# A change to a kernel

A Trainium2 kernel in Tile for eight cores. Each change is traced through the code before it is run; then its result is given, and at the end why.

## The inputs

From the reference program:

~~~python
kernel_name = 'mk_xattn_ffn_d1_seqx_r4_246e97'
~~~

The reference program's inputs, by name, type and shape, before any split over the cores:

~~~text
x: bfloat16 [2, 1024, 256]
ctx_1024: bfloat16 [2, 77, 256]
L0_xattn_Wq: bfloat16 [256, 256]
L0_xattn_bq: bfloat16 [256]
L0_xattn_Wk: bfloat16 [256, 256]
L0_xattn_bk: bfloat16 [256]
L0_ffn_Wr: bfloat16 [256, 8]
L0_ffn_W1: bfloat16 [8, 256, 1024]
L0_ffn_b1: bfloat16 [8, 1024]
L0_ffn_W2: bfloat16 [8, 1024, 256]
L0_ffn_b2: bfloat16 [8, 256]
~~~

## The kernel

This version passes the check below.

~~~python
from concourse import mybir
import concourse.bass as bass
from concourse.libnrt import PhysicalAddress, logical_to_physical_core_id
from concourse.replica_groups import get_dma_mask_from_physical
BF = mybir.dt.bfloat16
F32 = mybir.dt.float32
I16 = mybir.dt.int16
I32 = mybir.dt.int32
U32 = mybir.dt.uint32
PE_, ACT_, DVE_ = mybir.EngineType.PE, mybir.EngineType.Activation, mybir.EngineType.DVE
ALU = mybir.AluOpType
ACTF = mybir.ActivationFunctionType
AX = mybir.AxisListType
NC8 = ("core_a", "core_b", "hbm")
L = 77
C = 96
E = 8
def input_shard_spec():
    return {"x": (None, NC8, None)}
def kernel(tc, ins, outs):
    nc = tc.nc
    x, ctx = ins["x"], ins["ctx_1024"]
    Wq, bq, Wk, bk = (ins["L0_xattn_" + n] for n in ("Wq", "bq", "Wk", "bk"))
    Wr, W1, b1, W2, b2 = (ins["L0_ffn_" + n] for n in ("Wr", "W1", "b1", "W2", "b2"))
    out = outs[0]
    V, S, G, T = nc.vector, nc.scalar, nc.gpsimd, nc.tensor
    groups = [list(range(8))]
    with (
        tc.sbuf_pool(name="sb", bufs=1) as sb,
        tc.psum_pool(name="psy", bufs=1) as psy,
        tc.psum_pool(name="ps", bufs=6) as ps,
    ):
        cnt = [0]
        def sbt(shape, dt, name):
            return sb.tile(shape, dt, name=name)
        def pst(shape, dt=F32):
            cnt[0] += 1
            return ps.tile(shape, dt, tag="ps", name=f"ps{cnt[0]}")
        def scopy(o, i):
            S.activation(o, i, ACTF.Copy)
        ms = tc.manual_schedule()
        ms.__enter__()
        xt = sbt([128, 2, 256], BF, "xt")
        ct = sbt([L, 2, 256], BF, "ct")
        wq = sbt([128, 2, 256], BF, "wq")
        wk = sbt([128, 2, 256], BF, "wk")
        wr = sbt([128, 2, 8], BF, "wr")
        rqk = sbt([4, 128], BF, "rqk")
        rb1 = sbt([64, 128], BF, "rb1")
        b2r = sbt([8, 256], BF, "b2r")
        w1 = sbt([128, E, 2, 1024], BF, "w1")
        w2 = sbt([128, E, 8, 256], BF, "w2")
        S.preload_act_table_set("natural_log_exp_and_others")
        nc.sync.dma_start(out=xt[:], in_=x.rearrange("b t d -> t b d"))
        nc.scalar.dma_start(out=wk[:], in_=Wk.rearrange("(k p) d -> p k d", p=128))
        nc.sync.dma_start(out=wq[:], in_=Wq.rearrange("(k p) d -> p k d", p=128))
        nc.scalar.dma_start(out=ct[:], in_=ctx.rearrange("b t d -> t b d"))
        nc.sync.dma_start(out=rqk[0:2, :], in_=bq.rearrange("(k p) -> k p", p=128))
        nc.scalar.dma_start(out=rqk[2:4, :], in_=bk.rearrange("(k p) -> k p", p=128))
        for e in range(E):
            nc.sync.dma_start(out=w1[:, e], in_=W1[e].rearrange("(k p) f -> p k f", p=128))
            nc.sync.dma_start(out=w2[:, e], in_=W2[e].rearrange("(k p) d -> p k d", p=128))
            if e == 1:
                nc.sync.dma_start(out=b2r[:], in_=b2[:, :])
        pid = nc.sync.partition_id()
        ident = sbt([128, 128], BF, "ident")
        ones = sbt([128, 128], BF, "ones")
        zeros = sbt([128, 128], BF, "zeros")
        pw = sbt([128, 2], F32, "pw")
        mean_w = sbt([128, 128], BF, "mean_w")
        eights = sbt([128, 128], BF, "eights")
        w8f = sbt([128, 8], F32, "w8f")
        w8r = sbt([1, 8], BF, "w8r")
        upper8 = sbt([128, 128], BF, "upper8")
        slot = sbt([128, E, C], I16, "slot")
        slotc = sbt([128, E], F32, "slotc")
        wrc = sbt([128, 2, 8], F32, "wrc")
        wrh = sbt([128, 2, 2, 9], BF, "wrh")
        V.memset(ones[:], 1.0)
        V.memset(zeros[:], 0.0)
        V.memset(pw[:], 1e-5)
        V.memset(mean_w[:], 1.0 / 256)
        V.memset(eights[:], 8.0)
        V.memset(wrh[:, 0, :, 8:9], -1.0 / 256)
        V.memset(wrh[:, 1, :, 8:9], 0.0)
        G.affine_select(out=ident[:], in_=ones[:], compare_op=ALU.is_equal, fill=0.0,
                        base=0, pattern=[[-1, 128]], channel_multiplier=1)
        nc.gpsimd.dma_start(out=wr[:], in_=Wr.rearrange("(k p) e -> p k e", p=128))
        nc.gpsimd.dma_start(out=rb1[:], in_=b1.rearrange("e (k p) -> (e k) p", p=128))
        G.iota(w8f[:], pattern=[[-1, 8]], base=8, channel_multiplier=0,
               allow_small_or_imprecise_dtypes=True)
        G.tensor_copy(w8r[:], w8f[0:1, :])
        G.affine_select(out=upper8[:], in_=eights[:], compare_op=ALU.is_gt, fill=0.0,
                        base=0, pattern=[[1, 128]], channel_multiplier=-1)
        def warm(n):
            pw_ = pst([128, 64])
            for _ in range(n):
                T.matmul(pw_[:], ones[:], ones[:, 0:64], start=True, stop=True)
        fall = [sbt([128, 8, 256], BF, f"fall{b}") for b in range(2)]
        st = sbt([128, 2, 6], F32, "st")
        mv = sbt([128, 2, 2], F32, "mv")
        ve = sbt([128, 2], F32, "ve")
        r1 = sbt([128, 2], F32, "r1")
        xn = sbt([128, 2, 256], BF, "xn")
        xT = sbt([128, 2, 2, 128], BF, "xT")
        A = sbt([128, 2, 256], BF, "A")
        ctxT = sbt([128, 2, 2, L], BF, "ctxT")
        bqk = sbt([128, 4], BF, "bqk")
        b1c = sbt([128, 64], BF, "b1c")
        uv = sbt([128, 4], F32, "uv")
        vb = sbt([128, 2, 128], BF, "vb")
        M = sbt([128, 2, 2, L], BF, "M")
        xnT = sbt([128, 2, 2, 128], BF, "xnT")
        warm(36)
        for b in range(2):
            V.bn_stats(st[:, b], xt[:, b])
        for b in range(2):
            V.bn_aggr(mv[:, b], st[:, b])
        S.activation(ve[:], mv[:, :, 1], ACTF.Ln, bias=pw[:, 0:1])
        S.activation(r1[:], ve[:], ACTF.Exp, scale=-0.5)
        px = pst([128, 2, 2, 128], BF)
        for b in range(2):
            for k in range(2):
                T.transpose(px[:, b, k, :], xt[:, b, k * 128:(k + 1) * 128], ident[:])
        for b in range(2):
            V.tensor_scalar(xn[:, b], xt[:, b], mv[:, b, 0:1], r1[:, b:b + 1], ALU.subtract, ALU.mult)
        scopy(xT[:], px[:])
        warm(10)
        pas = [None, None]
        for m in (1, 0):
            pas[m] = pst([128, 256])
            for k in range(2):
                T.matmul(pas[m][:], wk[:, k, m * 128:(m + 1) * 128], wq[:, k, :], start=(k == 0), stop=(k == 1))
        V.tensor_scalar(A[:, 1, :], pas[1][:], 1.0 / 32, None, ALU.mult)
        S.activation(A[:, 0, :], pas[0][:], ACTF.Copy, scale=1.0 / 32)
        pr = pst([128, 4], BF)
        T.transpose(pr[:], rqk[:], ident[:4, :4])
        pc = pst([128, 2, 2, L + 1], BF)
        for k in range(2):
            for b in range(2):
                T.transpose(pc[:, k, b, 0:L], ct[:, b, k * 128:(k + 1) * 128], ident[:L, :L])
        pwr = pst([128, 8])
        for k in range(2):
            T.matmul(pwr[:], mean_w[:], wr[:, k, :], start=(k == 0), stop=(k == 1))
        V.tensor_copy(bqk[:], pr[:])
        V.tensor_copy(ctxT[:], pc[:, :, :, 0:L])
        pxn = pst([128, 2, 2, 128], BF)
        for b in range(2):
            for k in range(2):
                T.transpose(pxn[:, b, k, :], xn[:, b, k * 128:(k + 1) * 128], ident[:])
        V.tensor_copy(xnT[:], pxn[:])
        puv = pst([128, 4])
        for m in range(2):
            for k in range(2):
                T.matmul(puv[:, m:m + 1], wk[:, k, m * 128:(m + 1) * 128], bqk[:, k:k + 1], start=(k == 0), stop=(k == 1))
        for m in range(2):
            for k in range(2):
                T.matmul(puv[:, 2 + m:3 + m], wq[:, k, m * 128:(m + 1) * 128], bqk[:, 2 + k:3 + k], start=(k == 0), stop=(k == 1))
        V.tensor_scalar(uv[:], puv[:], 1.0 / 32, None, ALU.mult)
        G.tensor_copy(vb[:], uv[:, 0:2].unsqueeze(2).to_broadcast([128, 2, 128]))
        warm(4)
        pms = [pst([128, 2, L]) for _ in range(2)]
        for m in range(2):
            for k in (1, 0):
                T.matmul(pms[m][:], A[:, k, m * 128:(m + 1) * 128], ctxT[:, k, :, :], start=(k == 1), stop=(k == 0))
        S.activation(M[:, 0], pms[0][:], ACTF.Identity, bias=uv[:, 2:3])
        V.tensor_scalar(M[:, 1], pms[1][:], uv[:, 3:4], None, ALU.add)
        V.tensor_tensor(wrc[:], wr[:], pwr[:].unsqueeze(1).to_broadcast([128, 2, 8]), ALU.subtract)
        V.tensor_copy(wrh[:, 0, :, 0:8], wrc[:])
        V.tensor_tensor(wrh[:, 1, :, 0:8], wrc[:], wrh[:, 0, :, 0:8], ALU.subtract)
        G.iota(slot[:], pattern=[[-1, E], [8, C]], base=8, channel_multiplier=0)
        G.iota(slotc[:], pattern=[[-1, E]], base=8, channel_multiplier=8,
               allow_small_or_imprecise_dtypes=True)
        warm(10)
        psc = pst([128, 2, L])
        for b in range(2):
            for k in range(2):
                T.matmul(psc[:, b], xnT[:, b, k, :], M[:, k, b, :], start=(k == 0), stop=False)
            for k in range(2):
                T.matmul(psc[:, b], vb[:, k, :], ctxT[:, k, b, :], start=False, stop=(k == 1))
        g = sbt([L, 2, 2, 9], BF, "g")
        pg = pst([L, 2, 9])
        for b in range(2):
            for i in range(4):
                k, h_ = i // 2, i % 2
                T.matmul(pg[:, b, :], ctxT[:, k, b, :], wrh[:, h_, k, :], start=(i == 0), stop=(i == 3))
        nmx = sbt([128, 2], F32, "nmx")
        Pe = sbt([128, 2, L], F32, "Pe")
        P = sbt([128, 2, L], BF, "P")
        sm = sbt([128, 2], F32, "sm")
        rs = sbt([128, 2], F32, "rs")
        PT = sbt([L, 2, 128], BF, "PT")
        V.tensor_reduce(nmx[:], psc[:], AX.X, ALU.max, negate=True)
        V.tensor_copy(g[:, 0], pg[:])
        V.tensor_tensor(g[:, 1], pg[:], g[:, 0], ALU.subtract)
        for b in range(2):
            S.activation(Pe[:, b], psc[:, b], ACTF.Exp, bias=nmx[:, b:b + 1], accum_out=sm[:, b:b + 1])
        pys = [psy.tile([128, 256], F32, name=f"py{b}") for b in range(2)]
        for b in range(2):
            T.matmul(pys[b][:], ident[:], xt[:, b], start=True, stop=False, skip_group_check=True)
        plg = pst([128, 2, 9])
        T.matmul(plg[:], zeros[:], ones[:, 0:18], start=True, stop=False, skip_group_check=True)
        for b in range(2):
            for i in range(4):
                k, h_ = i // 2, i % 2
                T.matmul(plg[:, b], xT[:, b, k, :], wrh[:, h_, k, :], start=False, stop=False, skip_group_check=True)
        warm(18)
        V.reciprocal(rs[:], sm[:])
        V.tensor_tensor(P[:], Pe[:], rs[:].unsqueeze(2).to_broadcast([128, 2, L]), ALU.mult)
        ppt = pst([L, 2, 128], BF)
        for b in range(2):
            T.transpose(ppt[:, b], P[:, b], ident[:])
        V.tensor_copy(PT[:], ppt[:])
        warm(6)
        for b in range(2):
            for h_ in range(2):
                T.matmul(plg[:, b], PT[:, b], g[:, h_, b, :], start=False, stop=(h_ == 1), skip_group_check=True)
        for b in range(2):
            T.matmul(pys[b][:], PT[:, b], ct[:, b, :], start=False, stop=False, skip_group_check=True)
        warm(20)
        lm = sbt([128, 2], F32, "lm")
        lmn = sbt([128, 2], F32, "lmn")
        ew = sbt([128, 2, 8], F32, "ew")
        code = sbt([128, 2], F32, "code")
        oh = sbt([128, 2, 8], BF, "oh")
        ohr = sbt([128, 2, 8], F32, "ohr")
        pos = sbt([128, 2], F32, "pos")
        nmu = sbt([128, 2], F32, "nmu")
        mu = sbt([128, 2], F32, "mu")
        nmr = sbt([128, 1], F32, "nmr")
        lg = sbt([128, 2, 8], F32, "lg")
        sq = sbt([128, 256], F32, "sq")
        ssq = sbt([128, 2], F32, "ssq")
        ve2 = sbt([128, 2], F32, "ve2")
        r2 = sbt([128, 2], F32, "r2")
        h = sbt([128, 2, 256], BF, "h")
        nb2 = sbt([128, 2], F32, "nb2")
        el = sbt([128, 2, 8], F32, "el")
        pe = sbt([128, 2], F32, "pe")
        pmx = sbt([128, 2], F32, "pmx")
        ohg = sbt([128, 2, 8], BF, "ohg")
        Sm = sbt([128, 2, E, C], BF, "Sm")
        r8 = sbt([128, 2], F32, "r8")
        dg = sbt([128, 3, 2, 128], BF, "dg")
        posr = sbt([C, 2, 128], F32, "posr")
        gater = sbt([C, 2, 128], F32, "gater")
        V.tensor_copy(nmu[:], plg[:, :, 8])
        V.tensor_reduce(lm[:], plg[:, :, 0:8], AX.X, ALU.max)
        for b in range(2):
            S.activation(sq[:], pys[b][:], ACTF.Square, bias=nmu[:, b:b + 1], accum_out=ssq[:, b:b + 1])
        for b in range(2):
            V.scalar_tensor_tensor(ew[:, b], plg[:, b, 0:8], lm[:, b:b + 1], w8f[:], ALU.is_equal, ALU.mult)
        V.tensor_reduce(code[:], ew[:], AX.X, ALU.max)
        V.tensor_tensor(oh[:], w8f[:].unsqueeze(1).to_broadcast([128, 2, 8]),
                        code[:].unsqueeze(2).to_broadcast([128, 2, 8]), ALU.is_equal)
        V.tensor_scalar(mu[:], nmu[:], -1.0, None, ALU.mult)
        V.tensor_scalar(lmn[:], lm[:], -1.0, None, ALU.mult)
        V.tensor_copy(lg[:], plg[:, :, 0:8])
        S.activation(ve2[:], ssq[:], ACTF.Ln, bias=pw[:, 0:1], scale=1.0 / 256)
        S.activation(r2[:], ve2[:], ACTF.Exp, scale=-0.5)
        prk = pst([128, 2, 8])
        T.matmul(prk[:], zeros[:], ones[:, 0:16], start=True, stop=False, skip_group_check=True)
        for b in range(2):
            T.matmul(prk[:, b], ones[0:1, :], w8r[:], start=False, stop=False, skip_group_check=True)
        T.matmul(prk[:, 1], eights[:], oh[:, 0], start=False, stop=False, skip_group_check=True)
        for b in range(2):
            T.matmul(prk[:, b], upper8[:], oh[:, b], start=False, stop=True, skip_group_check=True)
        warm(16)
        prb = pst([128, 64], BF)
        T.transpose(prb[:], rb1[:], ident[:64, :64])
        pcnt = pst([128, 8])
        for b in range(2):
            T.matmul(pcnt[:], ones[:], oh[:, b], start=(b == 0), stop=(b == 1))
        warm(14)
        for b in range(2):
            V.tensor_tensor_reduce(ohr[:, b], oh[:, b], prk[:, b], 1.0, 0.0, ALU.mult, ALU.add, pos[:, b:b + 1])
        G.tensor_tensor(nmr[:], nmu[:, 1:2], r2[:, 1:2], ALU.mult)
        G.tensor_tensor(nb2[:], lmn[:], r2[:], ALU.mult)
        def build_s(hf):
            for b in range(2):
                V.tensor_scalar(Sm[:, b, hf * 4:hf * 4 + 4], slot[:, hf * 4:hf * 4 + 4], pos[:, b:b + 1], None, ALU.is_equal)
        build_s(0)
        G.tensor_tensor(r8[:], pos[:], code[:], ALU.subtract)
        for b in range(2):
            G.tensor_scalar(dg[:, 0, b], ident[:], r8[:, b:b + 1], None, ALU.mult)
            G.tensor_scalar(dg[:, 1, b], ident[:], code[:, b:b + 1], None, ALU.mult)
        S.activation(h[:, 1], pys[1][:], ACTF.Identity, bias=nmr[:], scale=r2[:, 1:2])
        V.tensor_scalar(h[:, 0], pys[0][:], mu[:, 0:1], r2[:, 0:1], ALU.subtract, ALU.mult)
        build_s(1)
        for b in range(2):
            S.activation(el[:, b], lg[:, b], ACTF.Exp, bias=nb2[:, b:b + 1], scale=r2[:, b:b + 1],
                         accum_out=pe[:, b:b + 1])
        V.tensor_copy(b1c[:], prb[:])
        key = sbt([128, 8], F32, "key")
        m8 = sbt([128, 8], F32, "m8")
        i8 = sbt([128, 8], U32, "i8")
        ef = sbt([128, 2], F32, "ef")
        kB = sbt([128, 1], F32, "kB")
        sel = sbt([128, 1], F32, "sel")
        dif = sbt([128, 1], F32, "dif")
        d2 = sbt([128, 1], F32, "d2")
        mB = sbt([128, 1], F32, "mB")
        ovd = sbt([128, 2], F32, "ovd")
        ovi = sbt([128, 2], I32, "ovi")
        ovn = sbt([128, 2], I32, "ovn")
        hs = sbt([128, 2, E, C], BF, "hs")
        pds = {}
        for hf in range(2):
            for k in range(2):
                pd = pst([128, 4, C])
                pds[hf, k] = pd
                for b in range(2):
                    T.matmul(pd[:], h[:, b, k * 128:(k + 1) * 128], Sm[:, b, hf * 4:hf * 4 + 4, :],
                             start=(b == 0), stop=(b == 1))
        V.tensor_copy(hs[:, 0, 0:4, :], pds[0, 0][:])
        scopy(hs[:, 1, 0:4, :], pds[0, 1][:])
        V.scalar_tensor_tensor(key[:], pcnt[:], 8.0, w8f[:], ALU.mult, ALU.add)
        V.max(m8[:], key[:])
        V.max_index(i8[:], m8[:], key[:])
        G.tensor_copy(ef[:], i8[:, 0:2])
        V.tensor_scalar(kB[:], m8[:, 0:1], float(8 * C), None, ALU.subtract)
        V.tensor_tensor(sel[:], kB[:], m8[:, 1:2], ALU.is_gt)
        V.tensor_tensor(mB[:], kB[:], m8[:, 1:2], ALU.max)
        G.tensor_scalar(ovd[:], ef[:], float(8 * C), None, ALU.subtract)
        G.tensor_tensor(dif[:], ef[:, 0:1], ef[:, 1:2], ALU.subtract)
        G.tensor_scalar(d2[:], dif[:], float(8 * C), sel[:, 0:1], ALU.subtract, ALU.mult)
        G.tensor_scalar(dif[:], dif[:], sel[:, 0:1], None, ALU.mult)
        G.tensor_tensor(ovd[:, 1:2], ovd[:, 1:2], d2[:], ALU.add)
        G.tensor_tensor(ef[:, 1:2], ef[:, 1:2], dif[:], ALU.add)
        G.tensor_copy(ovi[:], ef[:])
        G.tensor_copy(ovn[:, 0:1], m8[:, 0:1])
        G.tensor_copy(ovn[:, 1:2], mB[:])
        STs = sbt([C, E, 2, 128], BF, "STs")
        ohT = sbt([8, 2, 128], BF, "ohT")
        def rows_of(i0, i1, dst, copy):
            pb = pst([C, 2, 128])
            for i in range(i0, i1):
                T.matmul(pb[:], ones[:, 0:C], dg[:, i], start=(i == i0), stop=(i == i1 - 1))
            copy(dst[:], pb[:])
        def build_st(e):
            V.scalar_tensor_tensor(STs[:, e], posr[:], slotc[0:C, e:e + 1], gater[:], ALU.is_equal, ALU.mult)
        def b2_prep():
            po_ = pst([8, 2, 128], BF)
            for b in range(2):
                T.transpose(po_[:, b, :], ohg[:, b], ident[:])
            V.tensor_copy(ohT[:], po_[:])
        def b2_term():
            for b in range(2):
                T.matmul(pys[b][:], ohT[:, b, :], b2r[:], start=False, stop=False, skip_group_check=True)
        gls = {}
        osb = {}
        def mm1(e):
            gl = sb.tile([128, 8, C], BF, tag="gl", bufs=4, name=f"gl{e}")
            gls[e] = gl
            for hf in range(2):
                p1 = pst([128, 4, C])
                for j in range(4):
                    ft = hf * 4 + j
                    for k in range(2):
                        T.matmul(p1[:, j], w1[:, e, k, ft * 128:(ft + 1) * 128], hs[:, k, e, :],
                                 start=(k == 0), stop=(k == 1))
                z = sb.tile([128, 4, C], BF, tag="z", bufs=4, name=f"z{e}{hf}")
                V.tensor_tensor(z[:], p1[:], b1c[:, e * 8 + hf * 4:e * 8 + hf * 4 + 4].unsqueeze(2).to_broadcast([128, 4, C]), ALU.add)
                S.activation(gl[:, hf * 4:hf * 4 + 4], z[:], ACTF.Gelu)
        def mm2(e):
            p2 = pst([C, 256])
            for ft in range(8):
                T.matmul(p2[:], gls[e][:, ft], w2[:, e, ft, :], start=(ft == 0), stop=(ft == 7))
            o = sb.tile([C, 256], BF, tag="o", bufs=4, name=f"o{e}")
            osb[e] = o
            scopy(o[:], p2[:])
        def comb(e):
            for b in range(2):
                T.matmul(pys[b][:], STs[:, e, b, :], osb[e][:], start=False, stop=(e == E - 1),
                         skip_group_check=True)
        mm1(0)
        V.reciprocal(pmx[:], pe[:])
        V.tensor_copy(hs[:, 0, 4:8, :], pds[1, 0][:])
        scopy(hs[:, 1, 4:8, :], pds[1, 1][:])
        mm1(1)
        for b in range(2):
            G.tensor_scalar(ohg[:, b], oh[:, b], pmx[:, b:b + 1], None, ALU.mult)
            G.tensor_scalar(dg[:, 2, b], ident[:], pmx[:, b:b + 1], None, ALU.mult)
        mm1(2)
        mm2(0)
        rows_of(0, 2, posr, V.tensor_copy)
        rows_of(2, 3, gater, V.tensor_copy)
        mm2(1)
        build_st(0)
        mm1(3)
        b2_prep()
        mm2(2)
        build_st(1)
        comb(0)
        for e in range(3, E):
            if e + 1 < E:
                mm1(e + 1)
            build_st(e - 1)
            if e == 5:
                b2_term()
            if e + 1 < E:
                mm2(e)
            comb(e - 2)
        build_st(E - 1)
        p2 = pst([C, 256])
        for ft in range(8):
            T.matmul(p2[:], gls[E - 1][:, ft], w2[:, E - 1, ft, :], start=(ft == 0), stop=(ft == 7))
            if ft == 3:
                comb(E - 2)
        ov_ps = [pst([128, 2, C]), pst([C, 2, 128], BF), pst([128, 4, C]), pst([128, 4, C]), pst([C, 256])]
        def overflow(w):
            e = nc.values_load(ovi[0:1, w:w + 1], engines=[PE_, DVE_], min_val=0, max_val=E - 1,
                               skip_runtime_bounds_check_because="an index from max_index over 8 experts")
            pw_ = sb.tile([128, 2], F32, name=f"ov_pos{w}")
            V.tensor_scalar(pw_[:], pos[:], ovd[:, w:w + 1], None, ALU.add)
            s2 = sb.tile([128, 2, C], BF, name=f"ov_s{w}")
            g2 = sb.tile([128, 2, C], BF, name=f"ov_g{w}")
            for b in range(2):
                V.tensor_scalar(s2[:, b], slot[:, 0], pw_[:, b:b + 1], None, ALU.is_equal)
                V.tensor_scalar(g2[:, b], slot[:, 0], pw_[:, b:b + 1], pmx[:, b:b + 1], ALU.is_equal, ALU.mult)
            b1e = sb.tile([128, 8], BF, name=f"ov_b{w}")
            V.tensor_copy(b1e[:], b1c[:].rearrange("p (e f) -> p e f", e=E)[:, bass.ds(e, 1), :].rearrange("p o f -> p (o f)"))
            pd = ov_ps[0]
            for k in range(2):
                for b in range(2):
                    T.matmul(pd[:, k], h[:, b, k * 128:(k + 1) * 128], s2[:, b], start=(b == 0), stop=(b == 1))
            hs2 = sb.tile([128, 2, C], BF, name=f"ov_h{w}")
            V.tensor_copy(hs2[:], pd[:])
            pt_ = ov_ps[1]
            for b in range(2):
                T.transpose(pt_[:, b, :], g2[:, b], ident[:])
            st2 = sb.tile([C, 2, 128], BF, name=f"ov_st{w}")
            V.tensor_copy(st2[:], pt_[:])
            gl2 = sb.tile([128, 8, C], BF, name=f"ov_gl{w}")
            z2 = sb.tile([128, 8, C], BF, name=f"ov_z{w}")
            for hf in range(2):
                p1 = ov_ps[2 + hf]
                for j in range(4):
                    ft = hf * 4 + j
                    for k in range(2):
                        T.matmul(p1[:, j], w1[:, bass.ds(e, 1), k, ft * 128:(ft + 1) * 128].rearrange("p o f -> p (o f)"),
                                 hs2[:, k], start=(k == 0), stop=(k == 1))
                V.tensor_tensor(z2[:, hf * 4:hf * 4 + 4], p1[:],
                                b1e[:, hf * 4:hf * 4 + 4].unsqueeze(2).to_broadcast([128, 4, C]), ALU.add)
                S.activation(gl2[:, hf * 4:hf * 4 + 4], z2[:, hf * 4:hf * 4 + 4], ACTF.Gelu)
            p2 = ov_ps[4]
            for ft in range(8):
                T.matmul(p2[:], gl2[:, ft], w2[:, bass.ds(e, 1), ft, :].rearrange("p o f -> p (o f)"),
                         start=(ft == 0), stop=(ft == 7))
            o2 = sb.tile([C, 256], BF, name=f"ov_o{w}")
            V.tensor_copy(o2[:], p2[:])
            for b in range(2):
                T.matmul(pys[b][:], st2[:, b, :], o2[:], start=False, stop=True, skip_group_check=True)
        why = "a token count"
        n0 = nc.values_load(ovn[0:1, 0:1], engines=[PE_, ACT_, DVE_], min_val=0, max_val=4095,
                            skip_runtime_bounds_check_because=why)
        with tc.If(n0 > 8 * C + 8):
            overflow(0)
            n1 = nc.values_load(ovn[0:1, 1:2], engines=[PE_, ACT_, DVE_], min_val=0, max_val=4095,
                                skip_runtime_bounds_check_because=why)
            with tc.If(n1 > 8 * C + 8):
                overflow(1)
        osb[E - 1] = sbt([C, 256], BF, "o_last")
        scopy(osb[E - 1][:], p2[:])
        comb(E - 1)
        fins = [sbt([128, 256], BF, f"fin{b}") for b in range(2)]
        V.tensor_copy(fins[0][:], pys[0][:])
        scopy(fins[1][:], pys[1][:])
        ms.__exit__(None, None, None)
        pieces = [(b, slice(q * 64, q * 64 + 64)) for b in range(2) for q in range(2)]
        with tc.collective(replica_groups=groups, shared_outs=[f[:] for f in fall], sems=4) as cc:
            for arm in tc.SwitchCoreId([mybir.EngineType.Pool], n=128):
                rank = arm.logical % 8
                phys = [logical_to_physical_core_id(arm.logical - rank + r, arm.node_id_4) for r in range(8)]
                root = PhysicalAddress.from_phys(phys[0], node_id=arm.pa.node_id)
                for i, (b, q) in enumerate(pieces):
                    cc.remote_dma(
                        fall[b][q, rank], fins[b][q, :], remote_sem=cc.sems[i], pid=root.pnc, routing_id=root.rid,
                        dma_engine_mask=get_dma_mask_from_physical(arm.pa.phys, root.phys))
                if rank == 0:
                    total = sum(get_dma_mask_from_physical(p, root.phys).bit_count() for p in phys)
                    for i, (b, q) in enumerate(pieces):
                        cc.wait_inc(cc.sems[i], total, acquire=[fall[b][q]])
        with tc.If(pid == 0):
            for b, q in pieces:
                nc.sync.dma_start(out=out[b].rearrange("(r t) d -> t r d", t=128)[q], in_=fall[b][q])
~~~

## The check

Each version is built for the chip and then run in the instruction-level simulator with its race detector on. The run must end, and the outputs must be finite and agree with the reference within bounds. A version can fail by a data race, a semaphore race, a deadlock, NaN or inf, wrong values, a read of memory that it has not written, or a refusal by the build. The simulator fills memory that was never written with NaN and refuses most reads of bytes that still belong to an earlier tile. Tile gives a tile its slot at its first write; tiles of one tag take their slots in the order in which the code first writes them, while other ready work may be reordered; a deadlock over slots is found when the kernel is built.

## Change 1, to the kernel above

~~~diff
--- before.py
+++ after.py
@@ -57,11 +57,21 @@
         nc.scalar.dma_start(out=ct[:], in_=ctx.rearrange("b t d -> t b d"))
         nc.sync.dma_start(out=rqk[0:2, :], in_=bq.rearrange("(k p) -> k p", p=128))
         nc.scalar.dma_start(out=rqk[2:4, :], in_=bk.rearrange("(k p) -> k p", p=128))
-        for e in range(E):
+        def load_w1(e):
             nc.sync.dma_start(out=w1[:, e], in_=W1[e].rearrange("(k p) f -> p k f", p=128))
-            nc.sync.dma_start(out=w2[:, e], in_=W2[e].rearrange("(k p) d -> p k d", p=128))
+        def load_w2(e, n=1):
+            for i in range(n):
+                f = slice(i * 8 // n, (i + 1) * 8 // n)
+                nc.sync.dma_start(out=w2[:, e, f], in_=W2[e].rearrange("(k p) d -> p k d", p=128)[:, f])
+        for e in range(E - 2):
+            load_w1(e)
+            load_w2(e)
             if e == 1:
                 nc.sync.dma_start(out=b2r[:], in_=b2[:, :])
+        load_w1(E - 2)
+        load_w1(E - 1)
+        load_w2(E - 2)
+        load_w2(E - 1, 2)
         pid = nc.sync.partition_id()
         ident = sbt([128, 128], BF, "ident")
         ones = sbt([128, 128], BF, "ones")
@@ -73,7 +83,9 @@
         w8r = sbt([1, 8], BF, "w8r")
         upper8 = sbt([128, 128], BF, "upper8")
         slot = sbt([128, E, C], I16, "slot")
-        slotc = sbt([128, E], F32, "slotc")
+        NCH = 7
+        chn = [128, 128, 128, C, C, C, C]
+        slotc = sbt([128, NCH], F32, "slotc")
         wrc = sbt([128, 2, 8], F32, "wrc")
         wrh = sbt([128, 2, 2, 9], BF, "wrh")
         V.memset(ones[:], 1.0)
@@ -169,8 +181,11 @@
         V.tensor_copy(wrh[:, 0, :, 0:8], wrc[:])
         V.tensor_tensor(wrh[:, 1, :, 0:8], wrc[:], wrh[:, 0, :, 0:8], ALU.subtract)
         G.iota(slot[:], pattern=[[-1, E], [8, C]], base=8, channel_multiplier=0)
-        G.iota(slotc[:], pattern=[[-1, E]], base=8, channel_multiplier=8,
-               allow_small_or_imprecise_dtypes=True)
+        for j, p0, n, base in ((3, 0, 4, 4), (0, 0, 1, 8), (0, 96, 1, 7), (1, 0, 1, 8 * 32 + 7), (1, 64, 1, 6),
+                               (2, 0, 1, 5 - 8 * 32), (2, 0, -1, 8 * 64 + 6)):
+            p1_ = 128 if n > 0 else 32
+            G.iota(slotc[p0:p1_, j:j + abs(n)], pattern=[[-1, abs(n)]], base=base, channel_multiplier=8,
+                   allow_small_or_imprecise_dtypes=True)
         warm(10)
         psc = pst([128, 2, L])
         for b in range(2):
@@ -242,8 +257,8 @@
         Sm = sbt([128, 2, E, C], BF, "Sm")
         r8 = sbt([128, 2], F32, "r8")
         dg = sbt([128, 3, 2, 128], BF, "dg")
-        posr = sbt([C, 2, 128], F32, "posr")
-        gater = sbt([C, 2, 128], F32, "gater")
+        posr = sbt([128, 2, 128], F32, "posr")
+        gater = sbt([128, 2, 128], F32, "gater")
         V.tensor_copy(nmu[:], plg[:, :, 8])
         V.tensor_reduce(lm[:], plg[:, :, 0:8], AX.X, ALU.max)
         for b in range(2):
@@ -291,6 +306,10 @@
             S.activation(el[:, b], lg[:, b], ACTF.Exp, bias=nb2[:, b:b + 1], scale=r2[:, b:b + 1],
                          accum_out=pe[:, b:b + 1])
         V.tensor_copy(b1c[:], prb[:])
+        V.reciprocal(pmx[:], pe[:])
+        for b in range(2):
+            G.tensor_scalar(dg[:, 2, b], ident[:], pmx[:, b:b + 1], None, ALU.mult)
+            G.tensor_scalar(ohg[:, b], oh[:, b], pmx[:, b:b + 1], None, ALU.mult)
         key = sbt([128, 8], F32, "key")
         m8 = sbt([128, 8], F32, "m8")
         i8 = sbt([128, 8], U32, "i8")
@@ -330,15 +349,16 @@
         G.tensor_copy(ovi[:], ef[:])
         G.tensor_copy(ovn[:, 0:1], m8[:, 0:1])
         G.tensor_copy(ovn[:, 1:2], mB[:])
-        STs = sbt([C, E, 2, 128], BF, "STs")
+        STs = sbt([128, NCH, 2, 128], BF, "STs")
         ohT = sbt([8, 2, 128], BF, "ohT")
         def rows_of(i0, i1, dst, copy):
-            pb = pst([C, 2, 128])
+            pb = pst([128, 2, 128])
             for i in range(i0, i1):
-                T.matmul(pb[:], ones[:, 0:C], dg[:, i], start=(i == i0), stop=(i == i1 - 1))
+                T.matmul(pb[:], ones[:], dg[:, i], start=(i == i0), stop=(i == i1 - 1))
             copy(dst[:], pb[:])
-        def build_st(e):
-            V.scalar_tensor_tensor(STs[:, e], posr[:], slotc[0:C, e:e + 1], gater[:], ALU.is_equal, ALU.mult)
+        def build_st(j):
+            n = chn[j]
+            V.scalar_tensor_tensor(STs[0:n, j], posr[0:n], slotc[0:n, j:j + 1], gater[0:n], ALU.is_equal, ALU.mult)
         def b2_prep():
             po_ = pst([8, 2, 128], BF)
             for b in range(2):
@@ -349,6 +369,7 @@
                 T.matmul(pys[b][:], ohT[:, b, :], b2r[:], start=False, stop=False, skip_group_check=True)
         gls = {}
         osb = {}
+        oT = sbt([128, 2, 7 * C], BF, "oT")
         def mm1(e):
             gl = sb.tile([128, 8, C], BF, tag="gl", bufs=4, name=f"gl{e}")
             gls[e] = gl
@@ -363,51 +384,60 @@
                 V.tensor_tensor(z[:], p1[:], b1c[:, e * 8 + hf * 4:e * 8 + hf * 4 + 4].unsqueeze(2).to_broadcast([128, 4, C]), ALU.add)
                 S.activation(gl[:, hf * 4:hf * 4 + 4], z[:], ACTF.Gelu)
         def mm2(e):
-            p2 = pst([C, 256])
-            for ft in range(8):
-                T.matmul(p2[:], gls[e][:, ft], w2[:, e, ft, :], start=(ft == 0), stop=(ft == 7))
-            o = sb.tile([C, 256], BF, tag="o", bufs=4, name=f"o{e}")
-            osb[e] = o
-            scopy(o[:], p2[:])
-        def comb(e):
-            for b in range(2):
-                T.matmul(pys[b][:], STs[:, e, b, :], osb[e][:], start=False, stop=(e == E - 1),
-                         skip_group_check=True)
+            p2 = pst([128, 2, C])
+            for k in range(2):
+                for ft in range(8):
+                    T.matmul(p2[:, k], w2[:, e, ft, k * 128:(k + 1) * 128], gls[e][:, ft], start=(ft == 0), stop=(ft == 7))
+            scopy(oT[:, :, e * C:(e + 1) * C], p2[:])
+        def turn(j):
+            n = chn[j]
+            s0 = sum(chn[:j])
+            po = pst([n, 2, 128], BF)
+            for k in range(2):
+                T.transpose(po[:, k], oT[:, k, s0:s0 + n], ident[:])
+            o = sb.tile([128, 256], BF, tag="o", bufs=4, name=f"o{j}")
+            osb[j] = o
+            scopy(o[0:n, :], po[:].rearrange("p k d -> p (k d)"))
+        def comb(j):
+            n = chn[j]
+            for b in range(2):
+                T.matmul(pys[b][:], STs[0:n, j, b, :], osb[j][0:n, :], start=False, stop=False, skip_group_check=True)
         mm1(0)
-        V.reciprocal(pmx[:], pe[:])
         V.tensor_copy(hs[:, 0, 4:8, :], pds[1, 0][:])
         scopy(hs[:, 1, 4:8, :], pds[1, 1][:])
         mm1(1)
-        for b in range(2):
-            G.tensor_scalar(ohg[:, b], oh[:, b], pmx[:, b:b + 1], None, ALU.mult)
-            G.tensor_scalar(dg[:, 2, b], ident[:], pmx[:, b:b + 1], None, ALU.mult)
         mm1(2)
         mm2(0)
         rows_of(0, 2, posr, V.tensor_copy)
         rows_of(2, 3, gater, V.tensor_copy)
+        mm1(3)
         mm2(1)
         build_st(0)
-        mm1(3)
         b2_prep()
-        mm2(2)
-        build_st(1)
-        comb(0)
-        for e in range(3, E):
-            if e + 1 < E:
-                mm1(e + 1)
+        for e in range(2, E - 1):
+            if e + 2 < E:
+                mm1(e + 2)
             build_st(e - 1)
+            mm2(e)
+            turn(e - 2)
+            if e >= 3:
+                comb(e - 3)
             if e == 5:
                 b2_term()
-            if e + 1 < E:
-                mm2(e)
-            comb(e - 2)
-        build_st(E - 1)
-        p2 = pst([C, 256])
-        for ft in range(8):
-            T.matmul(p2[:], gls[E - 1][:, ft], w2[:, E - 1, ft, :], start=(ft == 0), stop=(ft == 7))
-            if ft == 3:
-                comb(E - 2)
-        ov_ps = [pst([128, 2, C]), pst([C, 2, 128], BF), pst([128, 4, C]), pst([128, 4, C]), pst([C, 256])]
+        build_st(NCH - 1)
+        comb(NCH - 3)
+        last = [pst([C, 128]) for _ in range(2)]
+        def mm2_last(k, fts):
+            for ft in fts:
+                T.matmul(last[k][:], gls[E - 1][:, ft], w2[:, E - 1, ft, k * 128:(k + 1) * 128],
+                         start=(ft == 0), stop=(ft == 7))
+        mm2_last(0, range(4))
+        turn(NCH - 2)
+        mm2_last(1, range(4))
+        mm2_last(0, range(4, 8))
+        comb(NCH - 2)
+        mm2_last(1, range(4, 8))
+        ov_ps = [pst([128, 256]), pst([C, 2, 128], BF), pst([128, 4, C]), pst([128, 4, C])]
         def overflow(w):
             e = nc.values_load(ovi[0:1, w:w + 1], engines=[PE_, DVE_], min_val=0, max_val=E - 1,
                                skip_runtime_bounds_check_because="an index from max_index over 8 experts")
@@ -420,12 +450,12 @@
                 V.tensor_scalar(g2[:, b], slot[:, 0], pw_[:, b:b + 1], pmx[:, b:b + 1], ALU.is_equal, ALU.mult)
             b1e = sb.tile([128, 8], BF, name=f"ov_b{w}")
             V.tensor_copy(b1e[:], b1c[:].rearrange("p (e f) -> p e f", e=E)[:, bass.ds(e, 1), :].rearrange("p o f -> p (o f)"))
-            pd = ov_ps[0]
+            pd = ov_ps[0][:, 0:2 * C].rearrange("p (k c) -> p k c", k=2)
             for k in range(2):
                 for b in range(2):
                     T.matmul(pd[:, k], h[:, b, k * 128:(k + 1) * 128], s2[:, b], start=(b == 0), stop=(b == 1))
             hs2 = sb.tile([128, 2, C], BF, name=f"ov_h{w}")
-            V.tensor_copy(hs2[:], pd[:])
+            V.tensor_copy(hs2[:], pd)
             pt_ = ov_ps[1]
             for b in range(2):
                 T.transpose(pt_[:, b, :], g2[:, b], ident[:])
@@ -443,12 +473,12 @@
                 V.tensor_tensor(z2[:, hf * 4:hf * 4 + 4], p1[:],
                                 b1e[:, hf * 4:hf * 4 + 4].unsqueeze(2).to_broadcast([128, 4, C]), ALU.add)
                 S.activation(gl2[:, hf * 4:hf * 4 + 4], z2[:, hf * 4:hf * 4 + 4], ACTF.Gelu)
-            p2 = ov_ps[4]
+            p2 = ov_ps[0][0:C, :]
             for ft in range(8):
-                T.matmul(p2[:], gl2[:, ft], w2[:, bass.ds(e, 1), ft, :].rearrange("p o f -> p (o f)"),
+                T.matmul(p2, gl2[:, ft], w2[:, bass.ds(e, 1), ft, :].rearrange("p o f -> p (o f)"),
                          start=(ft == 0), stop=(ft == 7))
             o2 = sb.tile([C, 256], BF, name=f"ov_o{w}")
-            V.tensor_copy(o2[:], p2[:])
+            V.tensor_copy(o2[:], p2)
             for b in range(2):
                 T.matmul(pys[b][:], st2[:, b, :], o2[:], start=False, stop=True, skip_group_check=True)
         why = "a token count"
@@ -460,9 +490,13 @@
                                 skip_runtime_bounds_check_because=why)
             with tc.If(n1 > 8 * C + 8):
                 overflow(1)
-        osb[E - 1] = sbt([C, 256], BF, "o_last")
-        scopy(osb[E - 1][:], p2[:])
-        comb(E - 1)
+        o_last = [sbt([C, 128], BF, f"o_last{k}") for k in range(2)]
+        V.tensor_copy(o_last[0][:], last[0][:])
+        scopy(o_last[1][:], last[1][:])
+        for k in range(2):
+            for b in range(2):
+                T.matmul(pys[b][:, k * 128:(k + 1) * 128], STs[0:C, NCH - 1, b, :], o_last[k][:], start=False,
+                         stop=(k == 1), skip_group_check=True)
         fins = [sbt([128, 256], BF, f"fin{b}") for b in range(2)]
         V.tensor_copy(fins[0][:], pys[0][:])
         scopy(fins[1][:], pys[1][:])
~~~

### Trace

1. The hunks, in order.
- Weight loads: `load_w1`/`load_w2` replace one loop. The last two experts load w1 first, and `w2[:, 7]` arrives in two DMAs.
- `NCH = 7`, `chn = [128,128,128,96,96,96,96]`, `slotc` becomes [128, 7].
- Seven `G.iota` calls fill `slotc`.
- `posr` and `gater` grow to 128 partitions.
- `V.reciprocal(pmx...)`, `dg[:, 2]` and `ohg` move ahead of `key`.
- `STs` becomes [128, 7, 2, 128]; `rows_of` and `build_st` change height.
- `oT` [128, 2, 672] is new. `mm2` yields a transposed product, `turn` transposes it back, and `comb` works per chunk.
- The main loop is reordered; `last` is two PSUM tiles of tag "ps".
- `ov_ps` drops from five tiles to four, with `ov_ps[0]` used twice.
- The tail uses `o_last[0..1]` and four half-width matmuls.

2. Loads. Experts 0 to 5 load in pairs, with `b2r` still after e = 1. Then come w1[6], w1[7], w2[6] and w2[7]. For n = 2 the slices are 0:4 and 4:8, each [128, 4, 256] on both sides. Every block of w1 and w2 is written exactly once. No load reads a tile, so queue order cannot block. The overflow's dynamic `bass.ds(e, 1)` read depends on all of them through Tile. Closed.

3. Does `slotc` match the chunk layout? The reference value is `slot` = 8 - e + 8c. Flat column s is e*96 + c, and chunks begin at 0, 128, 256, 384, 480, 576 and 672.
- Columns 3..6: base 4, step -1, so 4, 3, 2, 1 plus 8p: experts 4 to 7.
- Column 0: 8 + 8p is expert 0. Rows 96:128 are then overwritten with 7 + 8(p-96), expert 1, c = 0..31.
- Column 1: 263 + 8p is expert 1 from c = 32. At p = 63 it is 767 = 7 + 8*95. Rows 64:128 become 6 + 8(p-64), expert 2, c = 0..63.
- Column 2: -251 + 8p gives 5 at p = 32, expert 3. The entry with n = -1 sets `p1_` = 32 and rewrites rows 0:32 with 518 + 8p, expert 2, c = 64..95.
These values require the channel index to count from the operand's first partition for starts 96 and 64. The Trainium skill does not say how iota counts there. This is the one residual doubt; the bases are consistent with a relative count.

4. Are the overwrites ordered? Each narrower iota follows the wider one on the same engine. The Trainium skill's GPSIMD page says core k owns partitions 16k to 16k+15, so each rewritten partition belongs to the same core in both writes. The warning about other cores' partitions does not bite, and Tile tracks the overlap. Every row of all seven columns is written. Starts 64 and 96 have 64 and 32 rows, inside 128. Closed.

5. `rows_of`: `ones[:]` [128,128] against `dg[:, i]` [128,2,128] gives 128 rows and 256 fp32, 1 KiB of one bank. Position is r8 + code, where r8 is a multiple of 8 up to 2040 and exact in bf16. `build_st` takes all operands as 0:n, including the scalar `slotc[0:n, j:j+1]`. Equality on exact fp32 values selects only real slots, because overflowing ranks exceed c = 95 of their expert. Closed.

6. The earlier `pmx`. V waits for `pe`, from S's `el` activations. Those need `lg`, `nb2` and `r2`, all produced earlier. G's new `dg[:, 2]` and `ohg` wait for `pmx`, and the later `G.tensor_copy(ef...)` waits for V's `i8`, issued after the reciprocal. Nothing V does before that needs those G results. No cycle.

7. `mm2`: lhsT `w2[:, e, ft, k*128:...]` is [f, d] and rhs `gls[e][:, ft]` is [f, 96], giving [d, 96]. Group k = 0 closes at ft = 7 before k = 1 starts in the same bank, so clearing the bits harms no sum. The copy to `oT[:, :, e*C:(e+1)*C]` has shape [128,2,96] on both sides. `turn` transposes [128, n] with a 128-square identity into [n, 128] bf16, unit step, even length: the aligned form in the PSUM page. The rearranged copy gives row c, column k*128 + d. Correct.

8. Does each `turn` find its columns written?
- e = 2: after mm2(2), turn(0) reads 0:128, experts 0 and 1.
- e = 3: turn(1) reads 128:256, ending inside expert 2; then comb(0).
- e = 4: turn(2) reads 256:384, experts 2 and 3; comb(1).
- e = 5: turn(3), expert 4; comb(2), b2_term.
- e = 6: turn(4), expert 5; comb(3).
- After the loop: comb(4), turn(5) reads 576:672, expert 6, then comb(5). Chunk 6 is the tail.
`build_st` runs 0 early, 1..5 in the loop, and 6 after, each before its comb. The `o` tiles are read only over 0:n, as written. No unwritten read.

9. SBUF slots. `gl4` needs gl0, finished by mm2(0) earlier. `gl7` at e = 5 needs gl3, read by mm2(3) at e = 3. At mm1(3) exactly four are live, which is the bufs value. `o4` needs o0, read by comb(0) at e = 3. Each z is read by the next Gelu. Closed.

10. PSUM slots: two `psy` banks and six of "ps". In the loop each tile's reader is emitted directly after its writer, so the written order itself runs. At the end the first writes are last[0], turn(5)'s po, last[1], then four `ov_ps` inside the If. Could `ov_ps[3]` want the slot of last[0], which is read only after the If? A fixed ring of six would do that. Slots, however, come from a free pool, and po was released by its `scopy` before the If. Live tiles are 2 + 4 = 6. Closed.

11. Interleaved groups: `mm2_last` alternates between last[0] and last[1], which are separate tiles in separate banks, so their starts do not clear each other. Each runs ft 0..3 then 4..7, with start only at 0. Besides the other tile's matmuls, the gaps hold only turn and comb, in other banks. Good.

12. Overflow reuse. `pd` is 192 columns of `ov_ps[0]`, copied to `hs2` before `p2 = ov_ps[0][0:C, :]` starts. The p2 matmuls also need `gl2`, which derives from `hs2`. A second overflow begins with a start over the same tile after `o2`'s copy, tracked as a write after read. Shapes match.

13. Tail: `o_last[k]` [96,128] against `STs[0:C, 6, b, :]` [96,128] adds into columns k*128 of `pys[b]`, start False. The bits were set by the identity matmul over all 256 columns, so the halves accumulate. Does stop=False on half 0 matter? The PSUM page says the last flag has no observable effect, and `pys` was already read mid-group by the Square activation. V and S read separate banks. Closed.

14. Forecast. No definite fault appears. The riskiest new access is the set of partition-offset iotas, closed by `(0, 96, 1, 7)` and `(1, 64, 1, 6)` if the channel count is relative; otherwise wrong values would follow. The next risk is the slot count of step 10, closed by the drop to four `ov_ps` tiles. A pass is expected.

Verdict before the run: it passes the check (chance of passing: 86 in 100).

### Result

The version passed the check.

## Why change 1 passed

A near version deadlocked:

~~~text
concourse.bass_interp.DeadlockException: Deadlock detected!
Tile ps65_981 (needed by I-991, BassTileConditionalBlock from kernel.py::487) is waiting for a slot of tag 'ps' of pool 'ps' (bufs=6); only 2 of that tag's slots are held (by ps62_956, ps63_957), but this control-flow block can't start until as many are free as its body uses.
If the tiles on a line above must be live at the same time, raise bufs= for their tag or give some of them another tag.
Core 0, ins I-1116, InstTensorCopy from kernel.py::494 deadlocked waiting for instruction I-991, BassTileConditionalBlock from kernel.py::487 to start in instruction I-1116
[cut]
~~~

From that version to this one:

~~~diff
--- before.py
+++ after.py
@@ -438,5 +438,5 @@
         comb(NCH - 2)
         mm2_last(1, range(4, 8))
-        ov_ps = [pst([128, 2, C]), pst([C, 2, 128], BF), pst([128, 4, C]), pst([128, 4, C]), pst([C, 256])]
+        ov_ps = [pst([128, 256]), pst([C, 2, 128], BF), pst([128, 4, C]), pst([128, 4, C])]
         def overflow(w):
             e = nc.values_load(ovi[0:1, w:w + 1], engines=[PE_, DVE_], min_val=0, max_val=E - 1,
@@ -451,10 +451,10 @@
             b1e = sb.tile([128, 8], BF, name=f"ov_b{w}")
             V.tensor_copy(b1e[:], b1c[:].rearrange("p (e f) -> p e f", e=E)[:, bass.ds(e, 1), :].rearrange("p o f -> p (o f)"))
-            pd = ov_ps[0]
+            pd = ov_ps[0][:, 0:2 * C].rearrange("p (k c) -> p k c", k=2)
             for k in range(2):
                 for b in range(2):
                     T.matmul(pd[:, k], h[:, b, k * 128:(k + 1) * 128], s2[:, b], start=(b == 0), stop=(b == 1))
             hs2 = sb.tile([128, 2, C], BF, name=f"ov_h{w}")
-            V.tensor_copy(hs2[:], pd[:])
+            V.tensor_copy(hs2[:], pd)
             pt_ = ov_ps[1]
             for b in range(2):
@@ -474,10 +474,10 @@
                                 b1e[:, hf * 4:hf * 4 + 4].unsqueeze(2).to_broadcast([128, 4, C]), ALU.add)
                 S.activation(gl2[:, hf * 4:hf * 4 + 4], z2[:, hf * 4:hf * 4 + 4], ACTF.Gelu)
-            p2 = ov_ps[4]
+            p2 = ov_ps[0][0:C, :]
             for ft in range(8):
-                T.matmul(p2[:], gl2[:, ft], w2[:, bass.ds(e, 1), ft, :].rearrange("p o f -> p (o f)"),
+                T.matmul(p2, gl2[:, ft], w2[:, bass.ds(e, 1), ft, :].rearrange("p o f -> p (o f)"),
                          start=(ft == 0), stop=(ft == 7))
             o2 = sb.tile([C, 256], BF, name=f"ov_o{w}")
-            V.tensor_copy(o2[:], p2[:])
+            V.tensor_copy(o2[:], p2)
             for b in range(2):
                 T.matmul(pys[b][:], st2[:, b, :], o2[:], start=False, stop=True, skip_group_check=True)
~~~

The change could most easily have broken on the six slots of tag 'ps'. Both `last` tiles are filled before the `tc.If`. Their readers, `V.tensor_copy(o_last[0][:], last[0][:])` and `scopy(o_last[1][:], last[1][:])`, stand after it, so two slots stay held while the block starts.

The line that keeps it right is `ov_ps = [pst([128, 256]), pst([C, 2, 128], BF), pst([128, 4, C]), pst([128, 4, C])]`: 4 + 2 = 6. `pd` and `p2` share `ov_ps[0]`. The `p2` matmuls need `gl2`, which comes from `hs2`, the copy out of `pd`.

The near version made five tiles: 5 + 2 = 7 against bufs=6. Its message names two held slots, ps62_956 and ps63_957, and a tile that the block waits for, ps65_981. By the order of `pst` calls these are the two `last` tiles and `ov_ps[0]`. I-1116, at line 494, seven lines below the outer `tc.If` of line 487, is the copy of `last[0]`: it waits for the block to start, and the block waits for a slot that this copy would free. The rule comes from the message: this block, whose body's tiles hold no slot before it, cannot start until as many slots are free as its body uses. The earlier kernel held only one outside tile, `p2`, so 5 + 1 = 6.

The trace in hindsight. Step 10 decided it, with "Live tiles are 2 + 4 = 6".

Step 4 is false: "each rewritten partition belongs to the same core in both writes". Cores are counted from the operand's start, so partition 96 is core 6 in the wide write and core 0 in the one starting at 96; partition 64 is core 4, then core 0. Only the rewrite of rows 0:32 keeps its cores. The order of all three rewrites rests on a wait that Tile would have to emit; no run on a chip is shown.

Step 9 is false: "At mm1(3) exactly four are live". `mm2(0)` precedes it, so three remain unread: gl1, gl2, gl3.

The pass settles step 3's doubt for the simulator: the iota channel counts from the start partition. Step 3 rested on that guess.

To carry over. When tiles are filled before a conditional block and read after it, add them to the tiles of the same tag that the block's body uses, and compare the sum with bufs. Where Pool instructions with different start partitions write the same rows, count the cores from each start before giving a row the same core in both, and look for a wait or an explicit drain between them before calling them ordered.
